# A change to a kernel

A Trainium2 kernel in raw Bass. Each change is traced through the code before it is run; then its result is given, and at the end why.

## The inputs

The reference program's inputs, by name, type and shape:

~~~text
r_dense_features: float32 [2048, 128]
ids: int32 [2048, 26]
tbl_0: float32 [125000, 128]
tbl_1: float32 [1000, 128]
tbl_2: float32 [1250, 128]
tbl_3: float32 [1250, 128]
tbl_4: float32 [12500, 128]
tbl_5: float32 [1250, 128]
tbl_6: float32 [12500, 128]
tbl_7: float32 [1000, 128]
tbl_8: float32 [12500, 128]
tbl_9: float32 [12500, 128]
tbl_10: float32 [1000, 128]
tbl_11: float32 [12500, 128]
tbl_12: float32 [1250, 128]
tbl_13: float32 [12500, 128]
tbl_14: float32 [12500, 128]
tbl_15: float32 [12500, 128]
tbl_16: float32 [1250, 128]
tbl_17: float32 [1000, 128]
tbl_18: float32 [1250, 128]
tbl_19: float32 [1250, 128]
tbl_20: float32 [1000, 128]
tbl_21: float32 [1250, 128]
tbl_22: float32 [1000, 128]
tbl_23: float32 [1250, 128]
tbl_24: float32 [1250, 128]
tbl_25: float32 [1250, 128]
W_top1: float32 [607, 512]
b_top1: float32 [512]
W_top2: float32 [512, 256]
b_top2: float32 [256]
W_top3: float32 [256, 1]
~~~

## The kernel

This version passes the check below.

~~~python
from contextlib import ExitStack
import numpy as np
import concourse.bass as bass
from concourse import mybir
F32 = mybir.dt.float32
I32 = mybir.dt.int32
ALU = mybir.AluOpType
ACT = mybir.ActivationFunctionType
BATCH = 2048
D = 128
NF = 26
NV = NF + 1
SLOT = 32
P = 128
TILES = BATCH // P
PAIRS_OF_TILES = TILES // 2
H1, H2 = 512, 256
M1, M2 = H1 // P, H2 // P
SHIFTS = NV // 2
NPAIR = NV * SHIFTS
KT = 3
ROWS = NV // KT
KP = ROWS * SHIFTS
WIDE = NV + SHIFTS
GROUP = 4
NG = (NV + GROUP - 1) // GROUP
GROUPS = [list(range(g * GROUP, min(g * GROUP + GROUP, NV))) for g in range(NG)]
GATHERS = [sum(v < NF for v in vs) for vs in GROUPS]
TBANKS = 3
GRAM_BANKS = 2
QUADS = 4
PER_QUAD = P // QUADS
PER_BANK = PER_QUAD // GRAM_BANKS
def pair_rows():
    rows = []
    for i in range(NV):
        for t in range(1, SHIFTS + 1):
            a, b = sorted((i, (i + t) % NV))
            if b == NF:
                rows.append(D + a)
            else:
                rows.append(D + NF + a * NF - a * (a + 1) // 2 + b - a - 1)
    return rows
def build(nc, dense, ids, tables, w1_pairs, w1_dense, b1, w2, b2, w3, out):
    with ExitStack() as ctx:
        def sb(name, shape, dt=F32):
            return ctx.enter_context(nc.sbuf_tensor(name, shape, dt))
        def sem(name):
            return ctx.enter_context(nc.semaphore(name))
        ident = sb("ident", [P, P])
        w1p = sb("w1p", [KP, KT, H1])
        w1d = sb("w1d", [D, 2, H1])
        w1x = sb("w1x", [D, H1])
        w2s = sb("w2s", [P, M1, H2])
        w3s = sb("w3s", [P, M2])
        b1s = sb("b1s", [P, M1])
        b2s = sb("b2s", [P, M2])
        idx = [sb(f"idx{q}", [P, NF], I32) for q in range(2)]
        rows = [sb(f"rows{q}", [P, NV, D]) for q in range(2)]
        emb = [sb(f"emb{q}", [D, P, SLOT]) for q in range(2)]
        xT = [sb(f"xT{q}", [D, P]) for q in range(2)]
        gram = sb("gram", [P, SLOT, WIDE])
        packed = sb("packed", [P, NPAIR])
        feat = sb("feat", [KP, KT, P])
        h1 = sb("h1", [P, M1, P])
        h2 = sb("h2", [P, M2, P])
        y_sb = sb("y_sb", [1, P])
        psT = [ctx.enter_context(nc.psum_tensor(f"psT{b}", [P, GROUP, P], F32)) for b in range(TBANKS)]
        psG = ctx.enter_context(nc.psum_tensor("psG", [P, GRAM_BANKS, 512], F32))
        psF = ctx.enter_context(nc.psum_tensor("psF", [P, 4, P], F32))
        psH1 = ctx.enter_context(nc.psum_tensor("psH1", [P, M1, P], F32))
        psH2 = ctx.enter_context(nc.psum_tensor("psH2", [P, 4, P], F32))
        psY = psH2[0:1, M2, :]
        consts_loaded = sem("consts_loaded")
        ident_zeroed = sem("ident_zeroed")
        ident_ready = sem("ident_ready")
        pads_zeroed = sem("pads_zeroed")
        w1x_ready = sem("w1x_ready")
        ids_loaded = [sem(f"ids_loaded{q}") for q in range(2)]
        dense_loaded = [sem(f"dense_loaded{q}") for q in range(2)]
        gathered = [[sem(f"gathered{q}_{g}") for g in range(NG)] for q in range(2)]
        transposed = sem("transposed")
        emb_by_act = sem("emb_by_act")
        emb_by_dve = sem("emb_by_dve")
        gram_done = sem("gram_done")
        gram_turned = sem("gram_turned")
        packed_ready = sem("packed_ready")
        feat_turned = sem("feat_turned")
        feat_ready = sem("feat_ready")
        l1_done = sem("l1_done")
        h1_ready = sem("h1_ready")
        l2_done = sem("l2_done")
        h2_ready = sem("h2_ready")
        l3_done = sem("l3_done")
        y_copied = sem("y_copied")
        y_stored = sem("y_stored")
        N_CONSTS = 6
        def moved(pair, n):
            return (emb_by_dve if n % 2 else emb_by_act), NG * pair + (n // 2 + 1)
        def bank_before(pair, n):
            if n >= TBANKS:
                return pair, n - TBANKS
            return pair - 1, max(m for m in range(2 * NG) if m % TBANKS == n)
        def before(pair, q):
            return (pair, 0) if q else (pair - 1, 1)
        block = ctx.enter_context(nc.Block())
        @block.sync
        def _(sp):
            def load(pair, q, fresh):
                if not fresh:
                    sp.wait_ge(transposed, 2 * NG * pair + (NG * q - NG))
                at = bass.ds((2 * pair + q) * P, P)
                sp.dma_start(idx[q][:, :], ids[at, :]).then_inc(ids_loaded[q], 16)
                sp.dma_start(rows[q][:, NF, :], dense[at, :]).then_inc(dense_loaded[q], 16)
            load(0, 0, True)
            load(0, 1, True)
            with sp.Fori(1, PAIRS_OF_TILES) as pair:
                load(pair, 0, False)
                load(pair, 1, False)
        @block.gpsimd
        def _(pool):
            nc.gpsimd.memset(ident[:, :], 0.0).then_inc(ident_zeroed, 1)
            pool.wait_ge(ident_zeroed, 1)
            nc.gpsimd.affine_select(out=ident[:, :], in_=ident[:, :], compare_op=ALU.not_equal, fill=1.0,
                                    base=0, pattern=[[-1, P]], channel_multiplier=1).then_inc(ident_ready, 1)
            freed = pool.alloc_register("freed")
            def gather(pair, q, fresh):
                pool.wait_ge(ids_loaded[q], 16 * pair + 16)
                for g, vectors in enumerate(GROUPS):
                    if not fresh:
                        pool.wait_ge(transposed, freed)
                        pool.reg_add(freed, freed, 1)
                    for v in vectors:
                        if v < NF:
                            pool.indirect_dma_start(
                                out=rows[q][:, v, :], out_offset=None, in_=tables[v],
                                in_offset=bass.IndirectOffsetOnAxis(ap=idx[q][:, v:v + 1], axis=0),
                            ).then_inc(gathered[q][g], 16)
            gather(0, 0, True)
            gather(0, 1, True)
            pool.reg_mov(freed, 1)
            with pool.Fori(1, PAIRS_OF_TILES) as pair:
                gather(pair, 0, False)
                gather(pair, 1, False)
        def move_group(eng, copy, pair, q, g, fresh):
            n = NG * q + g
            eng.wait_ge(transposed, 2 * NG * pair + (n + 1))
            if not fresh:
                eng.wait_ge(gram_done, 2 * pair + (q - 1))
                if g == NG - 1:
                    eng.wait_ge(l1_done, 2 * pair + (q - 1))
            vectors = GROUPS[g]
            last = copy(emb[q][:, :, vectors[0]:vectors[-1] + 1],
                        psT[n % TBANKS][:, 0:len(vectors), :].rearrange("d v b -> d b v"))
            if g == NG - 1:
                last = copy(xT[q][:, :], psT[n % TBANKS][:, NF - vectors[0], :])
            return last
        @block.scalar
        def _(act):
            act.dma_start(w1p[:, :, :], w1_pairs).then_inc(consts_loaded, 16)
            act.dma_start(w1d[:, :, :], w1_dense).then_inc(consts_loaded, 16)
            act.dma_start(b1s[:, :], b1).then_inc(consts_loaded, 16)
            act.dma_start(w2s[:, :, :], w2).then_inc(consts_loaded, 16)
            act.dma_start(b2s[:, :], b2).then_inc(consts_loaded, 16)
            act.dma_start(w3s[:, :], w3).then_inc(consts_loaded, 16)
            def move(pair, q, fresh):
                for g in range(NG):
                    if (NG * q + g) % 2 == 0:
                        move_group(act, nc.scalar.copy, pair, q, g, fresh).then_inc(emb_by_act, 1)
            def head(pair, q, fresh):
                act.wait_ge(l1_done, 2 * pair + (q + 1))
                act.wait_ge(l2_done, 2 * pair + q)
                for m in range(M1):
                    nc.scalar.activation(h1[:, m, :], psH1[:, m, :], ACT.Relu,
                                         bias=b1s[:, m:m + 1]).then_inc(h1_ready, 1)
                act.wait_ge(l2_done, 2 * pair + (q + 1))
                act.wait_ge(l3_done, 2 * pair + q)
                for m in range(M2):
                    nc.scalar.activation(h2[:, m, :], psH2[:, m, :], ACT.Relu,
                                         bias=b2s[:, m:m + 1]).then_inc(h2_ready, 1)
                act.wait_ge(l3_done, 2 * pair + (q + 1))
                if not fresh:
                    act.wait_ge(y_stored, 32 * pair + 16 * q)
                nc.scalar.copy(y_sb[:, :], psY).then_inc(y_copied, 1)
                act.wait_ge(y_copied, 2 * pair + (q + 1))
                act.dma_start(out[:, bass.ds((2 * pair + q) * P, P)], y_sb[:, :]).then_inc(y_stored, 16)
            move(0, 0, True)
            act.wait_ge(consts_loaded, 16 * N_CONSTS)
            move(0, 1, True)
            head(0, 0, True)
            with act.Fori(1, PAIRS_OF_TILES) as pair:
                move(pair, 0, False)
                head(pair - 1, 1, False)
                move(pair, 1, False)
                head(pair, 0, False)
            head(PAIRS_OF_TILES - 1, 1, False)
            act.wait_ge(y_stored, 16 * TILES)
        @block.vector
        def _(dve):
            for q in range(2):
                nc.vector.memset(emb[q][:, :, NV:SLOT], 0.0).then_inc(pads_zeroed, 1)
            dve.wait_ge(consts_loaded, 16 * N_CONSTS)
            nc.vector.tensor_tensor(w1x[:, :], w1d[:, 0, :], w1d[:, 1, :], ALU.add).then_inc(w1x_ready, 1)
            def move(pair, q, gs, fresh):
                for g in gs:
                    if (NG * q + g) % 2 == 1:
                        move_group(dve, nc.vector.tensor_copy, pair, q, g, fresh).then_inc(emb_by_dve, 1)
            def take_features(pair, q):
                dve.wait_ge(feat_turned, 2 * pair + (q + 1))
                dve.wait_ge(l1_done, 2 * pair + q)
                nc.vector.tensor_copy(feat[:, :, :], psF[0:KP, 0:KT, :]).then_inc(feat_ready, 1)
            def turn_gram(pair, q):
                dve.wait_ge(gram_done, 2 * pair + (q + 1))
                dve.wait_ge(packed_ready, 2 * pair + q)
                for lo, n in ((0, NV), (NV, SHIFTS)):
                    src = psG[:, :, 0:PER_BANK * NV].rearrange("p k (g j) -> p j k g", j=NV)[:, 0:n, :, :]
                    dst = gram[:, :, lo:lo + n].rearrange("p i j -> p j i")
                    nc.vector.transpose(dst, src).then_inc(gram_turned, 1)
                dve.wait_ge(gram_turned, 4 * pair + (2 * q + 2))
                dve.wait_ge(feat_turned, 2 * pair + q)
                src = gram[:, :, :].rearrange("p i j -> p (i j)")[:, 1:NV * (WIDE + 1) + 1]
                src = src.rearrange("p (i j) -> p i j", j=WIDE + 1)[:, :, 0:SHIFTS]
                dst = packed[:, :].rearrange("p (i t) -> p i t", t=SHIFTS)
                nc.vector.tensor_copy(dst, src).then_inc(packed_ready, 1)
            move(0, 0, range(NG), True)
            turn_gram(0, 0)
            def step(pair, q, fresh):
                move(pair, q, range(0, 4), fresh)
                take_features(*before(pair, q))
                move(pair, q, range(4, NG), fresh)
                turn_gram(pair, q)
            step(0, 1, True)
            with dve.Fori(1, PAIRS_OF_TILES) as pair:
                step(pair, 0, False)
                step(pair, 1, False)
            take_features(PAIRS_OF_TILES - 1, 1)
        @block.tensor
        def _(pe):
            def turn_rows(pair, q, gs, fresh):
                for g in gs:
                    n = NG * q + g
                    if GATHERS[g]:
                        pe.wait_ge(gathered[q][g], (16 * GATHERS[g]) * pair + 16 * GATHERS[g])
                    if NF in GROUPS[g]:
                        pe.wait_ge(dense_loaded[q], 16 * pair + 16)
                    if not fresh or n >= TBANKS:
                        pe.wait_ge(*moved(*bank_before(pair, n)))
                    for k, v in enumerate(GROUPS[g]):
                        last = nc.tensor.transpose(psT[n % TBANKS][:, k, :], rows[q][:, v, :], ident[:, :])
                    last.then_inc(transposed, 1)
            def products(pair, q, bank):
                if bank == 0:
                    pe.wait_ge(*moved(pair, NG * q + NG - 1))
                    pe.wait_ge(*moved(pair, NG * q + NG - 2))
                    pe.wait_ge(gram_turned, 4 * pair + 2 * q)
                for g in range(PER_BANK):
                    for c in range(QUADS):
                        b = c * PER_QUAD + bank * PER_BANK + g
                        last = nc.tensor.matmul(
                            psG[c * SLOT:(c + 1) * SLOT, bank, g * NV:(g + 1) * NV],
                            emb[q][:, b, :], emb[q][:, b, 0:NV], start=True, stop=True)
                if bank == GRAM_BANKS - 1:
                    last.then_inc(gram_done, 1)
            def turn_features(pair, q):
                pe.wait_ge(packed_ready, 2 * pair + (q + 1))
                pe.wait_ge(feat_ready, 2 * pair + q)
                for k in range(KT):
                    last = nc.tensor.transpose(psF[0:KP, k, :], packed[:, k * KP:(k + 1) * KP], ident[:, :])
                last.then_inc(feat_turned, 1)
            def layer1(pair, q):
                pe.wait_ge(feat_ready, 2 * pair + (q + 1))
                pe.wait_ge(h1_ready, (2 * M1) * pair + M1 * q)
                for m in range(M1):
                    cols = slice(m * P, (m + 1) * P)
                    nc.tensor.matmul(psH1[:, m, :], w1x[:, cols], xT[q][:, :], start=True, stop=False)
                    for k in range(KT):
                        last = nc.tensor.matmul(psH1[:, m, :], w1p[:, k, cols], feat[:, k, :],
                                                start=False, stop=(k == KT - 1))
                last.then_inc(l1_done, 1)
            def layer2(pair, q):
                pe.wait_ge(h1_ready, (2 * M1) * pair + (M1 * q + M1))
                pe.wait_ge(y_copied, 2 * pair + q)
                for m in range(M2):
                    for k in range(M1):
                        last = nc.tensor.matmul(psH2[:, m, :], w2s[:, k, m * P:(m + 1) * P], h1[:, k, :],
                                                start=(k == 0), stop=(k == M1 - 1))
                last.then_inc(l2_done, 1)
            def layer3(pair, q):
                pe.wait_ge(h2_ready, (2 * M2) * pair + (M2 * q + M2))
                for k in range(M2):
                    last = nc.tensor.matmul(psY, w3s[:, k:k + 1], h2[:, k, :],
                                            start=(k == 0), stop=(k == M2 - 1))
                last.then_inc(l3_done, 1)
            pe.wait_ge(ident_ready, 1)
            turn_rows(0, 0, range(NG), True)
            pe.wait_ge(pads_zeroed, 2)
            products(0, 0, 0)
            products(0, 0, 1)
            pe.wait_ge(consts_loaded, 16 * N_CONSTS)
            pe.wait_ge(w1x_ready, 1)
            def step(pair, q, fresh):
                done = before(pair, q)
                turn_rows(pair, q, range(0, 4), fresh)
                turn_features(*done)
                turn_rows(pair, q, range(4, NG), fresh)
                layer1(*done)
                products(pair, q, 0)
                layer2(*done)
                products(pair, q, 1)
                layer3(*done)
            step(0, 1, True)
            with pe.Fori(1, PAIRS_OF_TILES) as pair:
                step(pair, 0, False)
                step(pair, 1, False)
            final = (PAIRS_OF_TILES - 1, 1)
            turn_features(*final)
            layer1(*final)
            layer2(*final)
            layer3(*final)
def kernel(**inputs):
    from concourse import bacc
    from concourse.bass_utils import run_bass_kernel_spmd
    w1 = np.asarray(inputs["W_top1"])
    w2 = np.asarray(inputs["W_top2"])
    w3 = np.asarray(inputs["W_top3"])
    arrays = {
        "dense": np.asarray(inputs["r_dense_features"]),
        "ids": np.asarray(inputs["ids"]),
        "w1_pairs": w1[pair_rows()].reshape(KT, KP, H1).transpose(1, 0, 2),
        "w1_dense": np.stack([w1[:D], w1[-D:]], axis=1),
        "b1": np.asarray(inputs["b_top1"]).reshape(M1, P).T,
        "w2": w2.reshape(M1, P, H2).transpose(1, 0, 2),
        "b2": np.asarray(inputs["b_top2"]).reshape(M2, P).T,
        "w3": w3.reshape(M2, P).T,
    }
    for f in range(NF):
        arrays[f"tbl_{f}"] = np.asarray(inputs[f"tbl_{f}"])
    arrays = {k: np.ascontiguousarray(v) for k, v in arrays.items()}
    nc = bacc.Bacc("TRN2", target_bir_lowering=False, num_devices=1)
    arg = {k: nc.dram_tensor(k, v.shape, mybir.dt.from_np(v.dtype), kind="ExternalInput").ap()
           for k, v in arrays.items()}
    out = nc.dram_tensor("y", [1, BATCH], F32, kind="ExternalOutput").ap()
    build(nc, arg["dense"], arg["ids"], [arg[f"tbl_{f}"] for f in range(NF)], arg["w1_pairs"],
          arg["w1_dense"], arg["b1"], arg["w2"], arg["b2"], arg["w3"], out)
    r = run_bass_kernel_spmd(nc, [arrays], core_ids=[0])
    return r.results[0]["y"].reshape(BATCH, 1)
~~~

## The check

Each version is built for the chip and then run in the instruction-level simulator with its race detector on. The run must end, and the outputs must be finite and agree with the reference within bounds. A version can fail by a data race, a semaphore race, a deadlock, NaN or inf, wrong values, a read of memory that it has not written, or a refusal by the build. The simulator fills memory that was never written with NaN and refuses most reads of bytes that still belong to an earlier tile. The race detector takes semaphore waits and drains, with what follows from them, as order. Queue order serves between TensorE's matmuls and transposes, except in the row-tile case below; on another engine it does not order a compute instruction's write after an earlier compute instruction's read, whatever the distance. It also counts as data races, when nothing orders them, two engines on one PSUM bank and 32-partition quadrant, reads included; two matmuls from different row tiles of one tiling mode into one bank and quadrant; and two Pool instructions in which different Q7 cores both read or both write the same 16 partitions, the cores being counted from each operand's start partition. A wait on an engine's compute instruction covers its earlier compute instructions. Most reads of SBUF or PSUM bytes last written under another tensor's name are refused, padding included.

## Change 1, to the kernel above

~~~diff
--- before.py
+++ after.py
@@ -3,13 +3,24 @@
 import concourse.bass as bass
 from concourse import mybir
 F32 = mybir.dt.float32
+F32R = mybir.dt.float32r
+F16 = mybir.dt.float16
 I32 = mybir.dt.int32
 ALU = mybir.AluOpType
 ACT = mybir.ActivationFunctionType
 BATCH = 2048
 D = 128
 NF = 26
+VOCAB = [125000, 1000, 1250, 1250, 12500, 1250, 12500, 1000, 12500, 12500, 1000, 12500, 1250,
+         12500, 12500, 12500, 1250, 1000, 1250, 1250, 1000, 1250, 1000, 1250, 1250, 1250]
+PICKED = [f for f in range(NF) if VOCAB[f] == min(VOCAB)]
+NP = len(PICKED)
+CH = 8
+KR = min(VOCAB) // CH
+GATHERED = [f for f in range(NF) if f not in PICKED]
 NV = NF + 1
+VECTORS = [NF] + GATHERED + PICKED
+NR = 1 + len(GATHERED)
 SLOT = 32
 P = 128
 TILES = BATCH // P
@@ -23,10 +34,19 @@
 KP = ROWS * SHIFTS
 WIDE = NV + SHIFTS
 GROUP = 4
-NG = (NV + GROUP - 1) // GROUP
-GROUPS = [list(range(g * GROUP, min(g * GROUP + GROUP, NV))) for g in range(NG)]
-GATHERS = [sum(v < NF for v in vs) for vs in GROUPS]
+NG = (NR + GROUP - 1) // GROUP
+GROUPS = [list(range(g * GROUP, min(g * GROUP + GROUP, NR))) for g in range(NG)]
+GATHERS = [sum(s > 0 for s in slots) for slots in GROUPS]
+LOOKS = NP // 2
 TBANKS = 3
+PASSAGE = ([x for k in range(LOOKS) for x in (("look", 0, k), ("turn", 0, k))]
+           + [("turn", 0, g) for g in range(LOOKS, NG)] + [("turn", 1, g) for g in range(NG)])
+MOVER = [x[0] == "look" or (x[1] == 0 and x[2] % 2 == 1 and x[2] >= LOOKS) or (x[1] == 1 and x[2] % 2 == 0)
+         for x in PASSAGE]
+assert len(PASSAGE) % TBANKS == 0
+EARLY = [[0, 1, 2, 3], [9, 10, 11]]
+LATE = [[4, 5, 6, 7, 8], [12, 13, 14]]
+AHEAD = [[0, 1], [2]]
 GRAM_BANKS = 2
 QUADS = 4
 PER_QUAD = P // QUADS
@@ -35,13 +55,13 @@
     rows = []
     for i in range(NV):
         for t in range(1, SHIFTS + 1):
-            a, b = sorted((i, (i + t) % NV))
+            a, b = sorted((VECTORS[i], VECTORS[(i + t) % NV]))
             if b == NF:
                 rows.append(D + a)
             else:
                 rows.append(D + NF + a * NF - a * (a + 1) // 2 + b - a - 1)
     return rows
-def build(nc, dense, ids, tables, w1_pairs, w1_dense, b1, w2, b2, w3, out):
+def build(nc, dense, ids, ids_picked, tables, w1_pairs, w1_dense, b1, w2, b2, w3, out):
     with ExitStack() as ctx:
         def sb(name, shape, dt=F32):
             return ctx.enter_context(nc.sbuf_tensor(name, shape, dt))
@@ -56,9 +76,18 @@
         b1s = sb("b1s", [P, M1])
         b2s = sb("b2s", [P, M2])
         idx = [sb(f"idx{q}", [P, NF], I32) for q in range(2)]
-        rows = [sb(f"rows{q}", [P, NV, D]) for q in range(2)]
+        rows = [sb(f"rows{q}", [P, NR, D]) for q in range(2)]
         emb = [sb(f"emb{q}", [D, P, SLOT]) for q in range(2)]
         xT = [sb(f"xT{q}", [D, P]) for q in range(2)]
+        raw = [sb(f"raw{j}", [KR, CH, D]) for j in range(2)]
+        high = [sb(f"high{f}", [KR, CH, D], F32R) for f in range(NP)]
+        low = [sb(f"low{f}", [KR, CH, D], F32R) for f in range(NP)]
+        row_i = sb("row_i", [KR, CH], I32)
+        row_f = sb("row_f", [KR, CH])
+        ids_int = sb("ids_int", [P, PAIRS_OF_TILES * 2 * NP], I32)
+        ids_col = sb("ids_col", [P, 2, NP], F16)
+        ident_h = sb("ident_h", [P, P], F16)
+        hot = [sb(f"hot{f}", [KR, CH, 2 * P], F32R) for f in range(NP)]
         gram = sb("gram", [P, SLOT, WIDE])
         packed = sb("packed", [P, NPAIR])
         feat = sb("feat", [KP, KT, P])
@@ -67,11 +96,13 @@
         y_sb = sb("y_sb", [1, P])
         psT = [ctx.enter_context(nc.psum_tensor(f"psT{b}", [P, GROUP, P], F32)) for b in range(TBANKS)]
         psG = ctx.enter_context(nc.psum_tensor("psG", [P, GRAM_BANKS, 512], F32))
+        psI = ctx.enter_context(nc.psum_tensor("psI", [P, 2, 2 * P], F32))
+        psH1 = ctx.enter_context(nc.psum_tensor("psH1", [P, M1, P], F32))
         psF = ctx.enter_context(nc.psum_tensor("psF", [P, 4, P], F32))
-        psH1 = ctx.enter_context(nc.psum_tensor("psH1", [P, M1, P], F32))
-        psH2 = ctx.enter_context(nc.psum_tensor("psH2", [P, 4, P], F32))
-        psY = psH2[0:1, M2, :]
+        psH2 = psF
+        psY = psF[0:1, KT, :]
         consts_loaded = sem("consts_loaded")
+        picks_loaded = sem("picks_loaded")
         ident_zeroed = sem("ident_zeroed")
         ident_ready = sem("ident_ready")
         pads_zeroed = sem("pads_zeroed")
@@ -79,6 +110,16 @@
         ids_loaded = [sem(f"ids_loaded{q}") for q in range(2)]
         dense_loaded = [sem(f"dense_loaded{q}") for q in range(2)]
         gathered = [[sem(f"gathered{q}_{g}") for g in range(NG)] for q in range(2)]
+        raw_loaded = [sem(f"raw_loaded{j}") for j in range(2)]
+        high_ready = sem("high_ready")
+        low_ready = sem("low_ready")
+        ident_h_ready = sem("ident_h_ready")
+        rows_numbered = sem("rows_numbered")
+        row_f_ready = sem("row_f_ready")
+        ids_col_ready = sem("ids_col_ready")
+        ids_spread = sem("ids_spread")
+        hot_ready = sem("hot_ready")
+        looked_up = sem("looked_up")
         transposed = sem("transposed")
         emb_by_act = sem("emb_by_act")
         emb_by_dve = sem("emb_by_dve")
@@ -96,11 +137,10 @@
         y_stored = sem("y_stored")
         N_CONSTS = 6
         def moved(pair, n):
-            return (emb_by_dve if n % 2 else emb_by_act), NG * pair + (n // 2 + 1)
-        def bank_before(pair, n):
-            if n >= TBANKS:
-                return pair, n - TBANKS
-            return pair - 1, max(m for m in range(2 * NG) if m % TBANKS == n)
+            ours = [m for m in range(len(PASSAGE)) if MOVER[m] == MOVER[n]]
+            return (emb_by_act if MOVER[n] else emb_by_dve), len(ours) * pair + (ours.index(n) + 1)
+        def bank_free(pair, n):
+            return moved(pair, n - TBANKS) if n >= TBANKS else moved(pair - 1, n - TBANKS + len(PASSAGE))
         def before(pair, q):
             return (pair, 0) if q else (pair - 1, 1)
         block = ctx.enter_context(nc.Block())
@@ -111,9 +151,14 @@
                     sp.wait_ge(transposed, 2 * NG * pair + (NG * q - NG))
                 at = bass.ds((2 * pair + q) * P, P)
                 sp.dma_start(idx[q][:, :], ids[at, :]).then_inc(ids_loaded[q], 16)
-                sp.dma_start(rows[q][:, NF, :], dense[at, :]).then_inc(dense_loaded[q], 16)
+                sp.dma_start(rows[q][:, 0, :], dense[at, :]).then_inc(dense_loaded[q], 16)
             load(0, 0, True)
             load(0, 1, True)
+            sp.dma_start(ids_int[:, :], ids_picked).then_inc(picks_loaded, 16)
+            for k, f in enumerate(PICKED):
+                if k >= 2:
+                    sp.wait_ge(low_ready, k - 1)
+                sp.dma_start(raw[k % 2][:, :, :], tables[f].rearrange("(p c) d -> p c d", c=CH)).then_inc(raw_loaded[k % 2], 16)
             with sp.Fori(1, PAIRS_OF_TILES) as pair:
                 load(pair, 0, False)
                 load(pair, 1, False)
@@ -123,18 +168,20 @@
             pool.wait_ge(ident_zeroed, 1)
             nc.gpsimd.affine_select(out=ident[:, :], in_=ident[:, :], compare_op=ALU.not_equal, fill=1.0,
                                     base=0, pattern=[[-1, P]], channel_multiplier=1).then_inc(ident_ready, 1)
+            nc.gpsimd.iota(row_i[:, :], pattern=[[1, CH]], base=0, channel_multiplier=CH).then_inc(rows_numbered, 1)
             freed = pool.alloc_register("freed")
             def gather(pair, q, fresh):
                 pool.wait_ge(ids_loaded[q], 16 * pair + 16)
-                for g, vectors in enumerate(GROUPS):
+                for g, slots in enumerate(GROUPS):
                     if not fresh:
                         pool.wait_ge(transposed, freed)
                         pool.reg_add(freed, freed, 1)
-                    for v in vectors:
-                        if v < NF:
+                    for s in slots:
+                        if s > 0:
+                            f = VECTORS[s]
                             pool.indirect_dma_start(
-                                out=rows[q][:, v, :], out_offset=None, in_=tables[v],
-                                in_offset=bass.IndirectOffsetOnAxis(ap=idx[q][:, v:v + 1], axis=0),
+                                out=rows[q][:, s, :], out_offset=None, in_=tables[f],
+                                in_offset=bass.IndirectOffsetOnAxis(ap=idx[q][:, f:f + 1], axis=0),
                             ).then_inc(gathered[q][g], 16)
             gather(0, 0, True)
             gather(0, 1, True)
@@ -142,18 +189,30 @@
             with pool.Fori(1, PAIRS_OF_TILES) as pair:
                 gather(pair, 0, False)
                 gather(pair, 1, False)
-        def move_group(eng, copy, pair, q, g, fresh):
-            n = NG * q + g
-            eng.wait_ge(transposed, 2 * NG * pair + (n + 1))
+        def emb_free(eng, pair, q):
+            eng.wait_ge(gram_done, 2 * pair + (q - 1))
+        def move(eng, copy, pair, q, n, fresh):
+            kind, _, g = PASSAGE[n]
+            bank = psT[n % TBANKS]
+            if kind == "look":
+                eng.wait_ge(looked_up, LOOKS * pair + (g + 1))
+                if not fresh:
+                    emb_free(eng, pair, 1)
+                slots = slice(NR + 2 * g, NR + 2 * g + 2)
+                for t in range(2):
+                    last = copy(emb[t][:, :, slots], bank[:, :, :].rearrange(
+                        "d (s t) b -> d t b s", t=2)[:, t, :, :])
+                return last
+            eng.wait_ge(transposed, 2 * NG * pair + (NG * q + g + 1))
             if not fresh:
-                eng.wait_ge(gram_done, 2 * pair + (q - 1))
-                if g == NG - 1:
+                emb_free(eng, pair, q)
+            slots = GROUPS[g]
+            last = copy(emb[q][:, :, slots[0]:slots[-1] + 1],
+                        bank[:, 0:len(slots), :].rearrange("d s b -> d b s"))
+            if g == 0:
+                if not fresh:
                     eng.wait_ge(l1_done, 2 * pair + (q - 1))
-            vectors = GROUPS[g]
-            last = copy(emb[q][:, :, vectors[0]:vectors[-1] + 1],
-                        psT[n % TBANKS][:, 0:len(vectors), :].rearrange("d v b -> d b v"))
-            if g == NG - 1:
-                last = copy(xT[q][:, :], psT[n % TBANKS][:, NF - vectors[0], :])
+                last = copy(xT[q][:, :], bank[:, 0, :])
             return last
         @block.scalar
         def _(act):
@@ -163,10 +222,10 @@
             act.dma_start(w2s[:, :, :], w2).then_inc(consts_loaded, 16)
             act.dma_start(b2s[:, :], b2).then_inc(consts_loaded, 16)
             act.dma_start(w3s[:, :], w3).then_inc(consts_loaded, 16)
-            def move(pair, q, fresh):
-                for g in range(NG):
-                    if (NG * q + g) % 2 == 0:
-                        move_group(act, nc.scalar.copy, pair, q, g, fresh).then_inc(emb_by_act, 1)
+            def fill(pair, q, fresh):
+                for n, x in enumerate(PASSAGE):
+                    if x[1] == q and MOVER[n]:
+                        move(act, nc.scalar.copy, pair, q, n, fresh).then_inc(emb_by_act, 1)
             def head(pair, q, fresh):
                 act.wait_ge(l1_done, 2 * pair + (q + 1))
                 act.wait_ge(l2_done, 2 * pair + q)
@@ -184,27 +243,40 @@
                 nc.scalar.copy(y_sb[:, :], psY).then_inc(y_copied, 1)
                 act.wait_ge(y_copied, 2 * pair + (q + 1))
                 act.dma_start(out[:, bass.ds((2 * pair + q) * P, P)], y_sb[:, :]).then_inc(y_stored, 16)
-            move(0, 0, True)
+            for k in range(NP):
+                act.wait_ge(raw_loaded[k % 2], 16 * (k // 2 + 1))
+                nc.scalar.copy(high[k][:, :, :], raw[k % 2][:, :, :]).then_inc(high_ready, 1)
+            fill(0, 0, True)
             act.wait_ge(consts_loaded, 16 * N_CONSTS)
-            move(0, 1, True)
+            fill(0, 1, True)
             head(0, 0, True)
             with act.Fori(1, PAIRS_OF_TILES) as pair:
-                move(pair, 0, False)
+                fill(pair, 0, False)
                 head(pair - 1, 1, False)
-                move(pair, 1, False)
+                fill(pair, 1, False)
                 head(pair, 0, False)
             head(PAIRS_OF_TILES - 1, 1, False)
             act.wait_ge(y_stored, 16 * TILES)
         @block.vector
         def _(dve):
-            for q in range(2):
-                nc.vector.memset(emb[q][:, :, NV:SLOT], 0.0).then_inc(pads_zeroed, 1)
-            dve.wait_ge(consts_loaded, 16 * N_CONSTS)
-            nc.vector.tensor_tensor(w1x[:, :], w1d[:, 0, :], w1d[:, 1, :], ALU.add).then_inc(w1x_ready, 1)
-            def move(pair, q, gs, fresh):
-                for g in gs:
-                    if (NG * q + g) % 2 == 1:
-                        move_group(dve, nc.vector.tensor_copy, pair, q, g, fresh).then_inc(emb_by_dve, 1)
+            def fill(pair, ns, fresh):
+                for n in ns:
+                    if not MOVER[n]:
+                        move(dve, nc.vector.tensor_copy, pair, PASSAGE[n][1], n, fresh).then_inc(emb_by_dve, 1)
+            def take_ids(pair, fresh):
+                if not fresh:
+                    dve.wait_ge(ids_spread, LOOKS * pair)
+                nc.vector.tensor_copy(ids_col[:, :, :].rearrange("p t k -> p (t k)"),
+                                      ids_int[:, bass.ds(2 * NP * pair, 2 * NP)]).then_inc(ids_col_ready, 1)
+            def mark(pair, g, fresh):
+                dve.wait_ge(ids_spread, LOOKS * pair + (g + 1))
+                if not fresh:
+                    dve.wait_ge(looked_up, LOOKS * pair + (g + 1 - LOOKS))
+                for k in (2 * g, 2 * g + 1):
+                    nc.vector.tensor_tensor(
+                        hot[k][:, :, :], psI[0:KR, k % 2, :].unsqueeze(1).broadcast_to([KR, CH, 2 * P]),
+                        row_f[:, :].unsqueeze(2).broadcast_to([KR, CH, 2 * P]), ALU.is_equal,
+                    ).then_inc(hot_ready, 1)
             def take_features(pair, q):
                 dve.wait_ge(feat_turned, 2 * pair + (q + 1))
                 dve.wait_ge(l1_done, 2 * pair + q)
@@ -222,36 +294,90 @@
                 src = src.rearrange("p (i j) -> p i j", j=WIDE + 1)[:, :, 0:SHIFTS]
                 dst = packed[:, :].rearrange("p (i t) -> p i t", t=SHIFTS)
                 nc.vector.tensor_copy(dst, src).then_inc(packed_ready, 1)
-            move(0, 0, range(NG), True)
+            for q in range(2):
+                nc.vector.memset(emb[q][:, :, NV:SLOT], 0.0).then_inc(pads_zeroed, 1)
+            dve.wait_ge(ident_ready, 1)
+            nc.vector.tensor_copy(ident_h[:, :], ident[:, :]).then_inc(ident_h_ready, 1)
+            dve.wait_ge(rows_numbered, 1)
+            nc.vector.tensor_copy(row_f[:, :], row_i[:, :]).then_inc(row_f_ready, 1)
+            dve.wait_ge(row_f_ready, 1)
+            dve.wait_ge(picks_loaded, 16)
+            take_ids(0, True)
+            for k in range(NP):
+                if k % 2 == 0:
+                    mark(0, k // 2, True)
+                dve.wait_ge(high_ready, k + 1)
+                nc.vector.tensor_tensor(low[k][:, :, :], raw[k % 2][:, :, :], high[k][:, :, :].bitcast(F32),
+                                        ALU.subtract).then_inc(low_ready, 1)
+            dve.wait_ge(consts_loaded, 16 * N_CONSTS)
+            nc.vector.tensor_tensor(w1x[:, :], w1d[:, 0, :], w1d[:, 1, :], ALU.add).then_inc(w1x_ready, 1)
+            def step(pair, q, fresh, more):
+                fill(pair, EARLY[q], fresh)
+                take_features(*before(pair, q))
+                fill(pair, LATE[q], fresh)
+                if more:
+                    if q == 0:
+                        take_ids(pair + 1, False)
+                    for g in AHEAD[q]:
+                        mark(pair + 1, g, False)
+                turn_gram(pair, q)
+            fill(0, EARLY[0] + LATE[0], True)
+            take_ids(1, False)
+            for g in AHEAD[0]:
+                mark(1, g, False)
             turn_gram(0, 0)
-            def step(pair, q, fresh):
-                move(pair, q, range(0, 4), fresh)
-                take_features(*before(pair, q))
-                move(pair, q, range(4, NG), fresh)
-                turn_gram(pair, q)
-            step(0, 1, True)
-            with dve.Fori(1, PAIRS_OF_TILES) as pair:
-                step(pair, 0, False)
-                step(pair, 1, False)
+            step(0, 1, True, True)
+            with dve.Fori(1, PAIRS_OF_TILES - 1) as pair:
+                step(pair, 0, False, True)
+                step(pair, 1, False, True)
+            step(PAIRS_OF_TILES - 1, 0, False, False)
+            step(PAIRS_OF_TILES - 1, 1, False, False)
             take_features(PAIRS_OF_TILES - 1, 1)
         @block.tensor
         def _(pe):
-            def turn_rows(pair, q, gs, fresh):
-                for g in gs:
-                    n = NG * q + g
-                    if GATHERS[g]:
-                        pe.wait_ge(gathered[q][g], (16 * GATHERS[g]) * pair + 16 * GATHERS[g])
-                    if NF in GROUPS[g]:
-                        pe.wait_ge(dense_loaded[q], 16 * pair + 16)
-                    if not fresh or n >= TBANKS:
-                        pe.wait_ge(*moved(*bank_before(pair, n)))
-                    for k, v in enumerate(GROUPS[g]):
-                        last = nc.tensor.transpose(psT[n % TBANKS][:, k, :], rows[q][:, v, :], ident[:, :])
-                    last.then_inc(transposed, 1)
+            def spread(pair, g, fresh):
+                pe.wait_ge(ids_col_ready, pair + 1)
+                if not fresh or g > 0:
+                    pe.wait_ge(hot_ready, NP * pair + 2 * g)
+                for j in range(2):
+                    for t in range(2):
+                        last = nc.tensor.matmul(psI[0:KR, j, t * P:(t + 1) * P],
+                                                ids_col[:, t, 2 * g + j:2 * g + j + 1].broadcast_to([P, KR]),
+                                                ident_h[:, :], start=True, stop=True)
+                last.then_inc(ids_spread, 1)
+            def bank_taken(pair, n, fresh):
+                if not fresh or n >= TBANKS:
+                    pe.wait_ge(*bank_free(pair, n))
+            def look(pair, n, fresh):
+                g = PASSAGE[n][2]
+                pe.wait_ge(hot_ready, NP * pair + (2 * g + 2))
+                bank_taken(pair, n, fresh)
+                for j in range(2):
+                    k = 2 * g + j
+                    if fresh:
+                        pe.wait_ge(low_ready, k + 1)
+                    parts = [(part, c) for part in (high[k], low[k]) for c in range(CH)]
+                    for m, (part, c) in enumerate(parts):
+                        last = nc.tensor.matmul(psT[n % TBANKS][:, 2 * j:2 * j + 2, :], part[:, c, :], hot[k][:, c, :],
+                                                start=(m == 0), stop=(m == len(parts) - 1))
+                last.then_inc(looked_up, 1)
+            def turn(pair, n, fresh):
+                _, q, g = PASSAGE[n]
+                pe.wait_ge(gathered[q][g], (16 * GATHERS[g]) * pair + 16 * GATHERS[g])
+                if g == 0:
+                    pe.wait_ge(dense_loaded[q], 16 * pair + 16)
+                bank_taken(pair, n, fresh)
+                for j, s in enumerate(GROUPS[g]):
+                    last = nc.tensor.transpose(psT[n % TBANKS][:, j, :], rows[q][:, s, :], ident[:, :])
+                last.then_inc(transposed, 1)
+            def pass_on(pair, ns, fresh):
+                for n in ns:
+                    (look if PASSAGE[n][0] == "look" else turn)(pair, n, fresh)
             def products(pair, q, bank):
                 if bank == 0:
-                    pe.wait_ge(*moved(pair, NG * q + NG - 1))
-                    pe.wait_ge(*moved(pair, NG * q + NG - 2))
+                    final = LATE[q][-1]
+                    pe.wait_ge(*moved(pair, final))
+                    pe.wait_ge(*moved(pair, max(n for n in range(final) if MOVER[n] != MOVER[final])))
                     pe.wait_ge(gram_turned, 4 * pair + 2 * q)
                 for g in range(PER_BANK):
                     for c in range(QUADS):
@@ -263,7 +389,7 @@
                     last.then_inc(gram_done, 1)
             def turn_features(pair, q):
                 pe.wait_ge(packed_ready, 2 * pair + (q + 1))
-                pe.wait_ge(feat_ready, 2 * pair + q)
+                pe.wait_ge(y_copied, 2 * pair + q)
                 for k in range(KT):
                     last = nc.tensor.transpose(psF[0:KP, k, :], packed[:, k * KP:(k + 1) * KP], ident[:, :])
                 last.then_inc(feat_turned, 1)
@@ -279,7 +405,6 @@
                 last.then_inc(l1_done, 1)
             def layer2(pair, q):
                 pe.wait_ge(h1_ready, (2 * M1) * pair + (M1 * q + M1))
-                pe.wait_ge(y_copied, 2 * pair + q)
                 for m in range(M2):
                     for k in range(M1):
                         last = nc.tensor.matmul(psH2[:, m, :], w2s[:, k, m * P:(m + 1) * P], h1[:, k, :],
@@ -291,27 +416,35 @@
                     last = nc.tensor.matmul(psY, w3s[:, k:k + 1], h2[:, k, :],
                                             start=(k == 0), stop=(k == M2 - 1))
                 last.then_inc(l3_done, 1)
-            pe.wait_ge(ident_ready, 1)
-            turn_rows(0, 0, range(NG), True)
+            def step(pair, q, fresh, more):
+                done = before(pair, q)
+                pass_on(pair, EARLY[q], fresh)
+                turn_features(*done)
+                pass_on(pair, LATE[q], fresh)
+                layer1(*done)
+                for bank in range(GRAM_BANKS):
+                    if bank == 1:
+                        layer2(*done)
+                    if more and bank < len(AHEAD[q]):
+                        spread(pair + 1, AHEAD[q][bank], False)
+                    products(pair, q, bank)
+                layer3(*done)
+            pe.wait_ge(ident_h_ready, 1)
+            for g in range(LOOKS):
+                spread(0, g, True)
+            pass_on(0, EARLY[0] + LATE[0], True)
             pe.wait_ge(pads_zeroed, 2)
-            products(0, 0, 0)
-            products(0, 0, 1)
+            for bank in range(GRAM_BANKS):
+                spread(1, AHEAD[0][bank], False)
+                products(0, 0, bank)
             pe.wait_ge(consts_loaded, 16 * N_CONSTS)
             pe.wait_ge(w1x_ready, 1)
-            def step(pair, q, fresh):
-                done = before(pair, q)
-                turn_rows(pair, q, range(0, 4), fresh)
-                turn_features(*done)
-                turn_rows(pair, q, range(4, NG), fresh)
-                layer1(*done)
-                products(pair, q, 0)
-                layer2(*done)
-                products(pair, q, 1)
-                layer3(*done)
-            step(0, 1, True)
-            with pe.Fori(1, PAIRS_OF_TILES) as pair:
-                step(pair, 0, False)
-                step(pair, 1, False)
+            step(0, 1, True, True)
+            with pe.Fori(1, PAIRS_OF_TILES - 1) as pair:
+                step(pair, 0, False, True)
+                step(pair, 1, False, True)
+            step(PAIRS_OF_TILES - 1, 0, False, False)
+            step(PAIRS_OF_TILES - 1, 1, False, False)
             final = (PAIRS_OF_TILES - 1, 1)
             turn_features(*final)
             layer1(*final)
@@ -333,6 +466,7 @@
         "b2": np.asarray(inputs["b_top2"]).reshape(M2, P).T,
         "w3": w3.reshape(M2, P).T,
     }
+    arrays["ids_picked"] = arrays["ids"][:, PICKED].reshape(TILES, P, NP).transpose(1, 0, 2).reshape(P, -1)
     for f in range(NF):
         arrays[f"tbl_{f}"] = np.asarray(inputs[f"tbl_{f}"])
     arrays = {k: np.ascontiguousarray(v) for k, v in arrays.items()}
@@ -340,7 +474,7 @@
     arg = {k: nc.dram_tensor(k, v.shape, mybir.dt.from_np(v.dtype), kind="ExternalInput").ap()
            for k, v in arrays.items()}
     out = nc.dram_tensor("y", [1, BATCH], F32, kind="ExternalOutput").ap()
-    build(nc, arg["dense"], arg["ids"], [arg[f"tbl_{f}"] for f in range(NF)], arg["w1_pairs"],
+    build(nc, arg["dense"], arg["ids"], arg["ids_picked"], [arg[f"tbl_{f}"] for f in range(NF)], arg["w1_pairs"],
           arg["w1_dense"], arg["b1"], arg["w2"], arg["b2"], arg["w3"], out)
     r = run_bass_kernel_spmd(nc, [arrays], core_ids=[0])
     return r.results[0]["y"].reshape(BATCH, 1)
~~~

### Trace

1. Hunks in order.
- Constants: `F32R`, `F16`. `PICKED` = 1, 7, 10, 17, 20, 22, so NP = 6, KR = 125, NR = 21, NG = 6, `GATHERS` = [3,4,4,4,4,1], LOOKS = 3.
- `PASSAGE` has 15 entries: looks at n = 0, 2, 4; tile-0 turns at 1, 3, 5–8; tile-1 turns at 9–14. Bank is n % 3. ScalarE moves 0, 2, 4, 6, 8, 9, 11, 13 (8); VectorE moves 1, 3, 5, 7, 10, 12, 14 (7).
- `pair_rows` goes through `VECTORS`.
- New SBUF: `raw`, `high`, `low`, `row_i`, `row_f`, `ids_int`, `ids_col`, `ident_h`, `hot`; `rows` shrinks.
- PSUM: new `psI`; `psH2` and `psY` now live in `psF`.
- New semaphores; `moved`, `bank_free`.
- SP: dense to slot 0; loads of `ids_int` and `raw`.
- Pool: `iota`; gathers by slot.
- `move` with look branch; ScalarE `high` copies.
- VectorE: `take_ids`, `mark`, `low`.
- TensorE: `spread`, `look`, `turn`; waits changed in `products`, `turn_features`, `layer2`; last pair peeled.
- Host: `ids_picked`.

2. Space. PSUM: 3 + 2 + `psI` + `psH1` + `psF` = 8 banks, each single tensor 2048 bytes. SBUF per partition: ident and weights 16928, idx 208, rows 21504, emb 32768, xT 1024, raw 8192, high and low 49152, hot 49152, small new tensors 728, gram to y_sb 11644: 191300 bytes. The Trainium skill, "SBUF — State Buffer", gives about 208 KiB usable, so it fits.

3. Values. `ids_picked` is tile-major, so `ds(12*pair, 12)` is `(t k)`; pair 7 reads columns 84–95 of 96. `spread` gives `psI[r, j, t*128+b]` = id of row b; ids below 1000 are exact in F16. `row_i` = 8p + c matches `"(p c) d"`. `look` writes slots 2j, 2j+1 as (j, t), which `"(s t)"` unpacks into emb slot 21+2g+j = `PICKED[2g+j]`. Group j = 0 stops before j = 1 issues `start`, so the cleared bits harm no open sum. `low` = raw − high restores what rounding removed. `xT` takes `bank[:, 0, :]`, the dense slot. The indices agree.

4. `raw` reuse. Can load k = 2 overwrite `raw[0]` early? It waits `low_ready >= 1`; low 0 waited `high_ready >= 1`, so both readers are done. VectorE's read of `raw` follows the DMA through ScalarE's `raw_loaded` wait. `raw_loaded[0]` goes 16, 32, 48, and each later DMA is issued only after the earlier wait was passed. k = 5 waits `low_ready >= 4`, which is low 3, the last reader of `raw[1]`.

5. Prologue progress. `take_ids(0)` → `spread(0,0)` → `mark(0,0)` (hot 2) → `spread(0,1)`; low 0, low 1; `mark(0,1)` (hot 4) → `spread(0,2)`; `mark(0,2)` at k = 4. None needs a look. Fresh looks wait `low_ready >= k+1`, which also covers `high[k]`. `ident_h_ready` follows `ident_ready`, so the transposes still see `ident`. `row_f` has its same-engine wait. `spread(1,0)` needs `ids_col_ready >= 2`, given after VectorE's move 7, whose turn TensorE has already issued.

6. `psI`, `hot`, `ids_col`. `spread(1,0)` waits `hot_ready >= 6`, both reads of `mark(0,2)`; `spread(4,1)` waits 26; `spread(7,2)` waits 46, after `mark(7,1)`. `mark(1,0)` waits `ids_spread >= 4` and `looked_up >= 1`, the look that read `hot[0..1]`; `mark(7,2)` waits 24 and 21, which is `look(6,2)`. `take_ids(p+1)` waits `ids_spread >= 3p+3`, the last reader of `ids_col`. `look(7,2)` waits 48, the final count. TensorE and VectorE alternate strictly on the bank.

7. `psT`. 15 % 3 = 0 keeps banks stable between pairs. For pair 1: n = 0 waits move 12 of pair 0, `emb_by_dve >= 6`; n = 1 waits move 13, `emb_by_act >= 8`; n = 2 waits move 14, `emb_by_dve >= 7`; n = 9 waits move 6, `emb_by_act >= 12`. The increment sits on the last copy and covers the first. ScalarE and VectorE reach one bank only with a TensorE write ordered between them.

8. `emb`, `xT`. A look move writes both tiles. Are both free? `emb_free(eng, pair, 1)` is `gram_done >= 2*pair`, the products of tile 2·pair−1 and the one before, all issued in earlier TensorE steps. `products(1,0,0)` waits move 8 (ScalarE 13) and move 7 (VectorE 11); `products(1,1,0)` waits move 14 (VectorE 14) and move 13 (ScalarE 16), which covers the looks into `emb[1]`. `xT[0]` waits `l1_done >= 2p−1`, `xT[1]` waits 2p, each the last `layer1` that read it. `layer1` reads `xT` after `feat_ready`, which descends from `gram_done` of that tile.

9. The shared bank `psF`, with two waits removed. For tile T:
- `turn_features` waits `y_copied >= T`, the last ScalarE access of T−1; that copy descends from `feat_ready >= T`, so the removed wait is implied.
- `take_features` waits `feat_turned >= T+1`.
- `layer2` writes slots 0–1 after `h1_ready >= 4T+4` ← `l1_done >= T+1` ← `feat_ready >= T+1`, so VectorE's read is over; the removed `y_copied` wait was passed in `turn_features`.
- `layer3` writes slot 3 after `h2_ready >= 2T+2`, both ScalarE reads.
The Trainium skill, "PSUM — Partial Sum Buffer", asks for guarding by bank and quadrant, and this chain gives it. Every read is under the name `psF` of freshly written slots.

10. Can the new `y_copied` wait close a cycle? In `step(p,0)` it needs `head(p−1,0)`, which precedes `fill(p,0)` on ScalarE and depends on `step(p−1,1)`. In `step(p,1)` it needs `head(p−1,1)`, fed by `step(p,0)`. On VectorE `mark(p+1,1)` precedes `turn_gram(p,0)`; TensorE's `spread(p+1,1)` comes after `layer2`, needing `h1_ready` from `head(p−1,1)`, which needs only `fill(p,0)` and `layer1`. `products(p,0,0)` needs `gram_turned >= 4p`, already given. The loop 1..6 marks pairs 2..7, and the peeled pair asks for none.

11. SP and Pool. `transposed` still counts 12 per pair in order tile 0, tile 1. `load(1,0)` waits 6 and `load(1,1)` waits 12, covering every gather's read of `idx`; `freed` runs 1, 2, … group by group. `iota` writes `row_i` from partition 0, another tensor than `ident`, each core on its own partitions.

12. Operands. `mark` takes one PSUM input and one SBUF input, within the limit of one. The `raw` DMA is F32 to F32, so no cast on SP; the F32R tensors are written by ScalarE and VectorE. Contractions of 125 rows start at partition 0, one row tile. On a step-0 stationary operand, F32R outputs of `tensor_tensor` and register supply for loop waits, the Trainium skill does not say; these stay open.

13. Weighing. No race, cycle, stale read or index error is certain or possible from the printed waits. The riskiest new access is `layer2` writing `psF` over the features, closed by `pe.wait_ge(h1_ready, ...)` through `l1_done` and `feat_ready`. The remaining risk is a build refusal on the open operands of step 12. The version is expected to pass.

Verdict before the run: it passes the check (chance of passing: 77 in 100).

### Result

The version passed the check.

## Why change 1 passed

A near version failed with a data race:

~~~text
PsumBankConflict: PSUM bank conflict (core 0): DVE READ(psI) and the earlier PE WRITE(psI) both use PSUM bank 5, partitions 0-31, and nothing orders them: the earlier instruction is PE instruction #4 and engine DVE is only synchronized with PE instructions through #2.
Prior Instruction I-863 :  PE Matmult out=[dt.float32@psI_set+384:[[512, 125], [1, 128]]] in=[dt.float16@ident_h_set:[[128, 128], [1, 128]], dt.float16@ids_col_set+7:[[12, 128], [0, 125]]] start_tensor_calc=True stop_tensor_calc=True tile_size=(128, 128) tile_position=(0, 0)  update:S[ids_spread]++1
[cut]
~~~

From that version to this one (the hunks that bear on the fault; 4 others are left out):

~~~diff
--- before.py
+++ after.py
@@ -267,12 +266,12 @@
             def take_ids(pair, fresh):
                 if not fresh:
-                    dve.wait_ge(ids_spread, NP * pair)
+                    dve.wait_ge(ids_spread, LOOKS * pair)
                 nc.vector.tensor_copy(ids_col[:, :, :].rearrange("p t k -> p (t k)"),
                                       ids_int[:, bass.ds(2 * NP * pair, 2 * NP)]).then_inc(ids_col_ready, 1)
-            def mark(pair, ks, fresh):
-                for k in ks:
-                    dve.wait_ge(ids_spread, NP * pair + (k + 1))
-                    if not fresh:
-                        dve.wait_ge(looked_up, LOOKS * pair + (k // 2 + 1 - LOOKS))
+            def mark(pair, g, fresh):
+                dve.wait_ge(ids_spread, LOOKS * pair + (g + 1))
+                if not fresh:
+                    dve.wait_ge(looked_up, LOOKS * pair + (g + 1 - LOOKS))
+                for k in (2 * g, 2 * g + 1):
                     nc.vector.tensor_tensor(
                         hot[k][:, :, :], psI[0:KR, k % 2, :].unsqueeze(1).broadcast_to([KR, CH, 2 * P]),
@@ -306,5 +305,6 @@
             take_ids(0, True)
             for k in range(NP):
-                mark(0, [k], True)
+                if k % 2 == 0:
+                    mark(0, k // 2, True)
                 dve.wait_ge(high_ready, k + 1)
                 nc.vector.tensor_tensor(low[k][:, :, :], raw[k % 2][:, :, :], high[k][:, :, :].bitcast(F32),
@@ -334,12 +336,13 @@
         @block.tensor
         def _(pe):
-            def spread(pair, k):
+            def spread(pair, g, fresh):
                 pe.wait_ge(ids_col_ready, pair + 1)
-                if not (isinstance(pair, int) and pair == 0 and k < 2):
-                    pe.wait_ge(hot_ready, NP * pair + (k - 1))
-                for t in range(2):
-                    last = nc.tensor.matmul(psI[0:KR, k % 2, t * P:(t + 1) * P],
-                                            ids_col[:, t, k:k + 1].broadcast_to([P, KR]), ident_h[:, :],
-                                            start=True, stop=True)
+                if not fresh or g > 0:
+                    pe.wait_ge(hot_ready, NP * pair + 2 * g)
+                for j in range(2):
+                    for t in range(2):
+                        last = nc.tensor.matmul(psI[0:KR, j, t * P:(t + 1) * P],
+                                                ids_col[:, t, 2 * g + j:2 * g + j + 1].broadcast_to([P, KR]),
+                                                ident_h[:, :], start=True, stop=True)
                 last.then_inc(ids_spread, 1)
             def bank_taken(pair, n, fresh):
~~~

The easiest place to break was `psI`. `[P, 2, 2 * P]` in F32 is 2048 bytes, one bank, so its halves cannot serve as a double buffer. The message counts an unordered DVE read and PE write of one bank and quadrant as a conflict. The Trainium skill, "PSUM — Partial Sum Buffer", agrees that different addresses there still collide.

The near version alternated halves by `k % 2`. `spread(0, 1)` skipped its `hot_ready` wait (`pair == 0 and k < 2`), and `mark(0, [0])` waited only `ids_spread >= 1`, which is PE #2. I-863 is PE #4, with k = 1 and t = 1: output offset 256 + 128 = 384, and `ids_col` offset 6 + 1 = 7. The printed part does not name the DVE instruction; in the printed code only `mark` reads `psI`, and `mark(0, [1])` already waits `ids_spread >= 2`, which is PE #4, so the read ordered only through #2 is that first `mark`, reading the other half.

Here `spread` fills both halves with four matmuls and increments `ids_spread` once, on the last. `mark` waits `ids_spread >= LOOKS * pair + (g + 1)`, so it follows all four. The next `spread` waits `pe.wait_ge(hot_ready, NP * pair + 2 * g)`, which covers both reads: 2 for `spread(0,1)`, 6 for `spread(1,0)`, 46 for `spread(7,2)`. The whole bank passes strictly between the two engines.

The trace in hindsight. Step 6 decided it: its counts 6, 26 and 46 on `hot_ready` and 4 and 24 on `ids_spread` recount correctly and give strict alternation on the `psI` bank, with step 5 covering pair 0. Step 13 ranked `layer2` on `psF` as riskiest; the near version's fault lay on `psI`. The pass settles step 12's open doubts (step-0 stationary operand, F32R outputs, registers for loop waits) for the build and the simulator only; on a chip they are not run.

To carry over. When a change adds a PSUM tensor indexed by `k % 2` between TensorE and another engine, compute its bytes per partition. If both halves lie in one 2 KiB bank on the same partitions, check that the reader waits for all writes to the bank and the next write waits for all reads, on the first trips too.
